# Start-up rework: joint weight and x tensors, chunked first loads, reordered first products and first three tiles

A Trainium2 kernel in raw Bass, reviewed for correctness before it was run.

## The reference

~~~python
import numpy as np
import jax
import jax.numpy as jnp
def _softmax(x, axis=-1):
    return jax.nn.softmax(x, axis=axis)
def _gelu(x):
    return jax.nn.gelu(x, approximate=True)
def _silu(x):
    return jax.nn.silu(x)
def _sigmoid(x):
    return jax.nn.sigmoid(x)
def _layernorm(x, axis=-1, eps=1e-05):
    m = jnp.mean(x, axis=axis, keepdims=True)
    v = jnp.var(x, axis=axis, keepdims=True)
    return (x - m) / jnp.sqrt(v + eps)
def _scatter_add(tgt, idx, src, axis=0):
    return tgt.at[idx].add(src)
def _segment_sum(src, seg, n):
    return jax.ops.segment_sum(src, seg, n)
kernel_name = 'mk_cond_resid_d1_seqx_r8_9592f3'
def setup_inputs(seed: int=0):
    np.random.seed(seed)
    _w = jnp.asarray
    def _rec_inputs():
        import jax
        import jax.numpy as jnp
        _rk = jax.random.key(seed)
        x = -0.000125 + 0.9999 * jax.random.normal(jax.random.fold_in(_rk, 1), (64, 32, 512), jnp.float32)
        _lenS = 32 - jax.random.randint(jax.random.fold_in(_rk, 7), (64,), 0, max(1, 32 // 4) + 1, jnp.int32)
        _lenS2 = 32 - jax.random.randint(jax.random.fold_in(_rk, 8), (64,), 0, max(1, 32 // 4) + 1, jnp.int32)
        itok_B_0_7 = jax.random.randint(jax.random.fold_in(_rk, 11), (64,), 0, 8, jnp.int32)
        return (x, itok_B_0_7)
    x, itok_B_0_7 = _rec_inputs()
    def _L0_cond_setup():
        import jax, jax.numpy as jnp
        import numpy as np
        TOP_K = 2
        LANG_BIAS = 5.0
        SCALING = 32.0 / 16.0
        LANGUAGE_PAD_ID = -1
        key = jax.random.key(seed)
        ks = jax.random.split(key, 6)
        B, T, D, O, E, R = (4, 256, 512, 512, 8, 16)
        x = jax.random.normal(ks[0], (B, T, D), dtype=jnp.float32)
        language_ids = jax.random.randint(ks[1], (B,), 0, E).astype(jnp.int64)
        W = jax.random.normal(ks[2], (O, D), dtype=jnp.float32) * (1.0 / np.sqrt(D))
        Wr = jax.random.normal(ks[3], (E, D), dtype=jnp.float32) * (1.0 / np.sqrt(D))
        A = jax.random.normal(ks[4], (E, R, D), dtype=jnp.float32) * (1.0 / np.sqrt(D))
        Bm = jax.random.normal(ks[5], (O, R), dtype=jnp.float32) * 0.0
        Bm = jnp.broadcast_to(Bm, (E, O, R)) + jax.random.normal(ks[5], (E, O, R), dtype=jnp.float32) * 0.02
        return {'x': x, 'language_ids': language_ids, 'W': W, 'Wr': Wr, 'A': A, 'B': Bm}
    _L0_cond_all = _L0_cond_setup()
    _L0_cond_in = {k: v for k, v in _L0_cond_all.items() if k in ('W', 'Wr', 'A', 'B')}
    del _L0_cond_all
    return {'x': x, 'itok_B_0_7': itok_B_0_7, 'L0_cond_W': _L0_cond_in['W'], 'L0_cond_Wr': _L0_cond_in['Wr'], 'L0_cond_A': _L0_cond_in['A'], 'L0_cond_B': _L0_cond_in['B']}
def reference(x, itok_B_0_7, L0_cond_W, L0_cond_Wr, L0_cond_A, L0_cond_B):
    import jax
    import jax.numpy as jnp
    def _L0_cond_ref(x, language_ids, W, Wr, A, B):
        import jax, jax.numpy as jnp
        import numpy as np
        TOP_K = 2
        LANG_BIAS = 5.0
        SCALING = 32.0 / 16.0
        LANGUAGE_PAD_ID = -1
        base = jnp.einsum('btd,od->bto', x, W)
        E = Wr.shape[0]
        logits = jnp.einsum('btd,ed->bte', x.astype(jnp.float32), Wr.astype(jnp.float32))
        expert_targets = language_ids
        valid = expert_targets >= 0
        tgt = jnp.where(valid, expert_targets, 0)
        bias = jax.nn.one_hot(tgt, E, dtype=logits.dtype) * LANG_BIAS
        bias = jnp.where(valid[:, None], bias, 0.0)
        logits = logits + bias[:, None, :]
        topw, topi = jax.lax.top_k(logits, TOP_K)
        weights = jax.nn.softmax(topw, axis=-1)
        gates = jnp.sum(jax.nn.one_hot(topi, E, dtype=weights.dtype) * weights[..., None], axis=-2)
        gates = gates.astype(x.dtype)
        h = jnp.einsum('btd,erd->bter', x, A)
        lora_out = jnp.einsum('bter,bte,eor->bto', h, gates, B)
        return base + SCALING * lora_out
    x = x + _L0_cond_ref(x, itok_B_0_7, L0_cond_W, L0_cond_Wr, L0_cond_A, L0_cond_B)
    return x
_drawn_inputs = setup_inputs
def setup_inputs(seed=0):
    import zlib
    import numpy as np
    out = dict(_drawn_inputs(seed))
    spreads = {}
    factors = {'L0_cond_Wr': 5.002}
    for name, (base, spread) in spreads.items():
        noise = np.random.default_rng([zlib.crc32(name.encode()), seed]).standard_normal(out[name].shape)
        drawn = base * np.exp(spread * noise) if base else spread * noise
        out[name] = jnp.asarray(drawn.astype(out[name].dtype))
    for name, factor in factors.items():
        out[name] = (out[name] * factor).astype(out[name].dtype)
    return out
~~~

## The kernel before

This version passed the check below.

~~~python
import concourse.bass as bass
from concourse import mybir
from contextlib import ExitStack
FP32 = mybir.dt.float32
FP32R = mybir.dt.float32r
BF16 = mybir.dt.bfloat16
I32 = mybir.dt.int32
U32 = mybir.dt.uint32
ALU = mybir.AluOpType
ACT = mybir.ActivationFunctionType
P = 128
SEQS, SEQ_LEN, D = 64, 32, 512
O = 512
E, R = 8, 16
TOKENS = SEQS * SEQ_LEN
TILES = TOKENS // P
KC = D // P
BANK = 512
ER = E * R
BASE = O // 2
REST = O - BASE
HEADS = REST + ER + E
SLOTS = 3
LANG_BIAS = 5.0
SCALING = 2.0
WARM_UP = 8
PEELED = (0, 1)
HALVES = (slice(0, D // 2), slice(D // 2, D))
GROUPS = 4
GROUPED = GROUPS * SLOTS
def cond_resid_program(nc: bass.Bass, xT: bass.AP, x: bass.AP, ids: bass.AP, w_heads: bass.AP,
                       w_base: bass.AP, b: bass.AP, out: bass.AP):
    ctx = ExitStack()
    with ctx:
        def sb(name, shape, dt=FP32):
            return ctx.enter_context(nc.sbuf_tensor(name, shape, dt))
        def ps(name):
            return ctx.enter_context(nc.psum_tensor(name, [P, BANK], FP32))
        def sem(name):
            return ctx.enter_context(nc.semaphore(name))
        xT_sb = sb("xT_sb", [P, TILES, KC * P])
        x_sb = sb("x_sb", [P, TILES, D])
        out_sb = sb("out_sb", [P, TILES, O])
        wh_sb = sb("wh_sb", [P, KC, HEADS])
        wh_hi = sb("wh_hi", [P, KC, HEADS], FP32R)
        wh_lo = sb("wh_lo", [P, KC, HEADS], FP32R)
        wb_sb = sb("wb_sb", [P, KC, BASE])
        wb_hi = sb("wb_hi", [P, KC, BASE], FP32R)
        wb_lo = sb("wb_lo", [P, KC, BASE], FP32R)
        b_sb = sb("b_sb", [ER, O])
        b_hi = sb("b_hi", [ER, O], FP32R)
        b_lo = sb("b_lo", [ER, O], FP32R)
        ids_sb = sb("ids_sb", [P, 1], I32)
        expert = sb("expert", [P, E], I32)
        bias = sb("bias", [P, E])
        ident = sb("ident", [P, P])
        zeros = sb("zeros", [P, P // 2])
        x_hi = [sb(f"x_hi{s}", [P, KC * P], FP32R) for s in range(SLOTS)]
        x_lo = [sb(f"x_lo{s}", [P, KC * P], FP32R) for s in range(SLOTS)]
        gh = [sb(f"gh{s}", [P, ER]) for s in range(SLOTS)]
        ghT_hi = [sb(f"ghT_hi{s}", [ER, P], FP32R) for s in range(SLOTS)]
        ghT_lo = [sb(f"ghT_lo{s}", [ER, P], FP32R) for s in range(SLOTS)]
        logits = sb("logits", [P, E])
        top = sb("top", [P, E])
        top_at = sb("top_at", [P, E], U32)
        top_atf = sb("top_atf", [P, 2])
        e2 = sb("e2", [P, 1])
        den = sb("den", [P, 1])
        rden = sb("rden", [P, 1])
        second = sb("second", [P, E])
        gate = sb("gate", [P, E])
        base_ps = [ps(f"base_ps{s}") for s in range(SLOTS)]
        heads_ps = [ps(f"heads_ps{s}") for s in range(SLOTS)]
        ghT_ps = ps("ghT_ps")
        warm_ps = ps("warm_ps")
        xT_first = [[sem(f"xT_first{t}_{h}") for h in range(2)] for t in PEELED]
        xT_third = sem("xT_third")
        xT_group = sem("xT_group")
        x_group = sem("x_group")
        xT_last = sem("xT_last")
        x_last = sem("x_last")
        wh_landed = [sem(f"wh_landed{k}") for k in range(KC)]
        wb_landed = [sem(f"wb_landed{k}") for k in range(KC)]
        b_landed = sem("b_landed")
        ids_landed = sem("ids_landed")
        out_stored = sem("out_stored")
        zeros_made = sem("zeros_made")
        ident_zeroed = sem("ident_zeroed")
        ident_made = sem("ident_made")
        expert_made = sem("expert_made")
        bias_made = sem("bias_made")
        wh_hi_made = sem("wh_hi_made")
        wh_lo_made = sem("wh_lo_made")
        wb_hi_made = sem("wb_hi_made")
        wb_lo_made = sem("wb_lo_made")
        b_hi_made = sem("b_hi_made")
        b_lo_made = sem("b_lo_made")
        half_hi_made = sem("half_hi_made")
        half_lo_made = sem("half_lo_made")
        x_hi_made = sem("x_hi_made")
        x_lo_made = sem("x_lo_made")
        heads_done = sem("heads_done")
        base_done = sem("base_done")
        logits_made = sem("logits_made")
        top_made = sem("top_made")
        top_at_made = sem("top_at_made")
        top_atf_made = sem("top_atf_made")
        e2_made = sem("e2_made")
        den_made = sem("den_made")
        rden_made = sem("rden_made")
        second_made = sem("second_made")
        gate_made = sem("gate_made")
        gh_made = sem("gh_made")
        transposed = sem("transposed")
        ghT_hi_made = sem("ghT_hi_made")
        ghT_lo_made = sem("ghT_lo_made")
        lora_heads_done = sem("lora_heads_done")
        lora_base_done = sem("lora_base_done")
        heads_read = sem("heads_read")
        out_made = sem("out_made")
        block = ctx.enter_context(nc.Block())
        @block.sync
        def _(sp):
            def load(dst, src, t, n, landed):
                sp.dma_start(dst[:, bass.ds(t, n), :], src[:, bass.ds(t, n), :]).then_inc(landed, 16)
            def store(t, n):
                sp.dma_start(out[:, bass.ds(t, n), :], out_sb[:, bass.ds(t, n), :]).then_inc(out_stored, 16)
            def load_half(t, h):
                sp.dma_start(xT_sb[:, t, HALVES[h]], xT[:, t, HALVES[h]]).then_inc(xT_first[t][h], 16)
            def load_weights(k):
                sp.dma_start(wh_sb[:, k, :], w_heads[:, k, :]).then_inc(wh_landed[k], 16)
                sp.dma_start(wb_sb[:, k, :], w_base[:, k, :]).then_inc(wb_landed[k], 16)
            load_half(0, 0)
            load_half(1, 0)
            load_weights(1)
            load_half(0, 1)
            load_half(1, 1)
            load_weights(2)
            load_weights(3)
            load(xT_sb, xT, 2, 1, xT_third)
            sp.dma_start(ids_sb[:, :], ids.rearrange("(s a) o -> s a o", a=1)
                         .to_broadcast([SEQS, P // SEQS, 1])).then_inc(ids_landed, 16)
            sp.dma_start(b_sb[:, :], b).then_inc(b_landed, 16)
            load(xT_sb, xT, 3, SLOTS, xT_group)
            load(x_sb, x, 0, SLOTS, x_group)
            with sp.Fori(0, GROUPS - 2) as g:
                sp.wait_ge(xT_group, 16 * g + 16)
                sp.wait_ge(x_group, 16 * g + 16)
                load(xT_sb, xT, SLOTS * g + 3 + SLOTS, SLOTS, xT_group)
                load(x_sb, x, SLOTS * g + SLOTS, SLOTS, x_group)
            sp.wait_ge(x_group, 16 * (GROUPS - 1))
            load(x_sb, x, GROUPED - SLOTS, SLOTS, x_group)
            load(xT_sb, xT, GROUPED, TILES - GROUPED, xT_last)
            load(x_sb, x, GROUPED, TILES - GROUPED, x_last)
            with sp.Fori(0, GROUPS) as g:
                sp.wait_ge(out_made, SLOTS * g + SLOTS)
                store(SLOTS * g, SLOTS)
            for t in range(GROUPED, TILES - 1):
                sp.wait_ge(out_made, t + 1)
                store(t, 1)
            sp.wait_ge(heads_read, TILES)
            sp.dma_start(out[:, TILES - 1, BASE:O], out_sb[:, TILES - 1, BASE:O]).then_inc(out_stored, 16)
            sp.wait_ge(out_made, TILES)
            sp.dma_start(out[:, TILES - 1, 0:BASE], out_sb[:, TILES - 1, 0:BASE]).then_inc(out_stored, 16)
            sp.wait_ge(out_stored, 16 * (GROUPS + TILES - 1 - GROUPED + 2))
        @block.gpsimd
        def _(pool):
            nc.gpsimd.memset(zeros[:, :], 0.0).then_inc(zeros_made, 1)
            nc.gpsimd.memset(ident[:, :], 0.0).then_inc(ident_zeroed, 1)
            nc.gpsimd.iota(expert[:, :], pattern=[[1, E]], base=0, channel_multiplier=0).then_inc(expert_made, 1)
            pool.wait_ge(ident_zeroed, 1)
            nc.gpsimd.affine_select(out=ident[:, :], in_=ident[:, :], compare_op=ALU.not_equal, fill=1.0, base=0,
                                    pattern=[[-1, P]], channel_multiplier=1).then_inc(ident_made, 1)
            def x_lower(t, s):
                pool.wait_ge(x_hi_made, t - 1)
                nc.gpsimd.tensor_tensor(x_lo[s][:, :], xT_sb[:, t, :], x_hi[s][:, :].bitcast(FP32),
                                        ALU.subtract).then_inc(x_lo_made, 1)
            for h, half in enumerate(HALVES):
                for t in PEELED:
                    pool.wait_ge(half_hi_made, 2 * h + t + 1)
                    nc.gpsimd.tensor_tensor(x_lo[t][:, half], xT_sb[:, t, half], x_hi[t][:, half].bitcast(FP32),
                                            ALU.subtract).then_inc(half_lo_made, 1)
            with pool.Fori(0, GROUPS) as g:
                for j in range(2, 2 + SLOTS):
                    x_lower(SLOTS * g + j, j % SLOTS)
            for t in range(2 + GROUPED, TILES):
                x_lower(t, t % SLOTS)
        @block.scalar
        def _(act):
            def half_upper(t, h):
                act.wait_ge(xT_first[t][h], 16)
                nc.scalar.activation(x_hi[t][:, HALVES[h]], xT_sb[:, t, HALVES[h]],
                                     ACT.Copy).then_inc(half_hi_made, 1)
            def x_upper(t, s, landed, count):
                act.wait_ge(landed, count)
                if not (isinstance(t, int) and t < SLOTS):
                    act.wait_ge(base_done, t - SLOTS + 1)
                nc.scalar.activation(x_hi[s][:, :], xT_sb[:, t, :], ACT.Copy).then_inc(x_hi_made, 1)
            def ghT_upper(t, s):
                act.wait_ge(transposed, t + 1)
                nc.scalar.activation(ghT_hi[s][:, :], ghT_ps[:, 0:P], ACT.Copy).then_inc(ghT_hi_made, 1)
            def exponential(t):
                act.wait_ge(top_made, t + 1)
                nc.scalar.activation(e2[:, :], top[:, 0:1], ACT.Exp, scale=-1.0,
                                     bias=top[:, 1:2]).then_inc(e2_made, 1)
            def weights_upper(k):
                act.wait_ge(wh_landed[k], 16)
                nc.scalar.activation(wh_hi[:, k, :], wh_sb[:, k, :], ACT.Copy).then_inc(wh_hi_made, 1)
                act.wait_ge(wb_landed[k], 16)
                nc.scalar.activation(wb_hi[:, k, :], wb_sb[:, k, :], ACT.Copy).then_inc(wb_hi_made, 1)
            act.dma_start(wh_sb[:, 0, :], w_heads[:, 0, :]).then_inc(wh_landed[0], 16)
            act.dma_start(wb_sb[:, 0, :], w_base[:, 0, :]).then_inc(wb_landed[0], 16)
            half_upper(0, 0)
            weights_upper(0)
            half_upper(1, 0)
            weights_upper(1)
            half_upper(0, 1)
            half_upper(1, 1)
            weights_upper(2)
            weights_upper(3)
            x_upper(2, 2, xT_third, 16)
            exponential(0)
            act.wait_ge(b_landed, 16)
            nc.scalar.activation(b_hi[:, :], b_sb[:, :], ACT.Copy, scale=SCALING).then_inc(b_hi_made, 1)
            def step(t, j, landed, count):
                x_upper(t + 1, (j + 1) % SLOTS, landed, count)
                ghT_upper(t - 1, (j - 1) % SLOTS)
                exponential(t)
            exponential(1)
            ghT_upper(0, 0)
            with act.Fori(0, GROUPS - 1) as g:
                for j in range(2, 2 + SLOTS):
                    step(SLOTS * g + j, j, xT_group, 16 * g + 16)
            for t in range(GROUPED - 1, TILES - 1):
                step(t, t, xT_last, 16)
            exponential(TILES - 1)
            ghT_upper(TILES - 2, (TILES - 2) % SLOTS)
            ghT_upper(TILES - 1, (TILES - 1) % SLOTS)
        @block.vector
        def _(dve):
            def ghT_lower(t, s):
                dve.wait_ge(ghT_hi_made, t + 1)
                nc.vector.tensor_tensor(ghT_lo[s][:, :], ghT_ps[:, 0:P], ghT_hi[s][:, :].bitcast(FP32),
                                        ALU.subtract).then_inc(ghT_lo_made, 1)
            def best_two(t, s):
                dve.wait_ge(heads_done, t + 1)
                nc.vector.tensor_tensor(logits[:, :], heads_ps[s][:, HEADS - E:HEADS], bias[:, :],
                                        ALU.add).then_inc(logits_made, 1)
                dve.wait_ge(bias_made, 1)
                dve.wait_ge(logits_made, t + 1)
                nc.vector.max(top[:, :], logits[:, :]).then_inc(top_made, 1)
                dve.wait_ge(bias_made, 1)
                dve.wait_ge(top_made, t + 1)
                nc.vector.max_index(top_at[:, :], top[:, :], logits[:, :]).then_inc(top_at_made, 1)
                dve.wait_ge(top_at_made, t + 1)
                nc.vector.tensor_copy(top_atf[:, :], top_at[:, 0:2]).then_inc(top_atf_made, 1)
                dve.wait_ge(e2_made, t + 1)
                nc.vector.tensor_scalar(den[:, :], e2[:, :], 1.0, None, ALU.add).then_inc(den_made, 1)
            def gates(t):
                dve.wait_ge(top_atf_made, t + 1)
                nc.vector.tensor_scalar(second[:, :], expert[:, :], top_atf[:, 1:2], e2[:, :],
                                        ALU.is_equal, ALU.mult).then_inc(second_made, 1)
                dve.wait_ge(den_made, t + 1)
                nc.vector.reciprocal(rden[:, :], den[:, :]).then_inc(rden_made, 1)
                dve.wait_ge(second_made, t + 1)
                nc.vector.scalar_tensor_tensor(gate[:, :], expert[:, :], top_atf[:, 0:1], second[:, :],
                                               ALU.is_equal, ALU.add).then_inc(gate_made, 1)
            def gated(t, s):
                dve.wait_ge(rden_made, t + 1)
                dve.wait_ge(gate_made, t + 1)
                nc.vector.scalar_tensor_tensor(
                    gh[s][:, :].rearrange("p (e r) -> p e r", r=R),
                    heads_ps[s][:, REST:REST + ER].rearrange("p (e r) -> p e r", r=R), rden[:, :],
                    gate[:, :].rearrange("p (e a) -> p e a", a=1).to_broadcast([P, E, R]),
                    ALU.mult, ALU.mult).then_inc(gh_made, 1)
            def out_rest(t, s, landed, count):
                dve.wait_ge(lora_heads_done, t + 1)
                dve.wait_ge(landed, count)
                nc.vector.tensor_tensor(out_sb[:, t, BASE:O], heads_ps[s][:, 0:REST], x_sb[:, t, BASE:O],
                                        ALU.add).then_inc(heads_read, 1)
            def out_base(t, s):
                dve.wait_ge(lora_base_done, t + 1)
                nc.vector.tensor_tensor(out_sb[:, t, 0:BASE], base_ps[s][:, 0:BASE], x_sb[:, t, 0:BASE],
                                        ALU.add).then_inc(out_made, 1)
            def step(t, j, landed, count):
                s, before = j % SLOTS, (j - 1) % SLOTS
                ghT_lower(t - 1, before)
                best_two(t, s)
                gates(t)
                gated(t, s)
                out_rest(t - 1, before, landed, count)
                out_base(t - 1, before)
            for k in range(KC):
                dve.wait_ge(wh_hi_made, k + 1)
                nc.vector.tensor_tensor(wh_lo[:, k, :], wh_sb[:, k, :], wh_hi[:, k, :].bitcast(FP32),
                                        ALU.subtract).then_inc(wh_lo_made, 1)
                dve.wait_ge(wb_hi_made, k + 1)
                nc.vector.tensor_tensor(wb_lo[:, k, :], wb_sb[:, k, :], wb_hi[:, k, :].bitcast(FP32),
                                        ALU.subtract).then_inc(wb_lo_made, 1)
            dve.wait_ge(expert_made, 1)
            dve.wait_ge(ids_landed, 16)
            nc.vector.tensor_scalar(bias[:, :], expert[:, :], ids_sb[:, :], LANG_BIAS, ALU.is_equal,
                                    ALU.mult).then_inc(bias_made, 1)
            dve.wait_ge(bias_made, 1)
            best_two(0, 0)
            gates(0)
            gated(0, 0)
            dve.wait_ge(b_hi_made, 1)
            nc.vector.scalar_tensor_tensor(b_lo[:, :], b_sb[:, :], SCALING, b_hi[:, :].bitcast(FP32), ALU.mult,
                                           ALU.subtract).then_inc(b_lo_made, 1)
            best_two(1, 1)
            gates(1)
            gated(1, 1)
            ghT_lower(0, 0)
            out_rest(0, 0, x_group, 16)
            out_base(0, 0)
            step(2, 2, x_group, 16)
            step(3, 3, x_group, 16)
            with dve.Fori(1, GROUPS) as g:
                for j in range(1, 1 + SLOTS):
                    step(SLOTS * g + j, j, x_group, 16 * g + 16)
            for t in range(GROUPED + 1, TILES - 2):
                step(t, t, x_last, 16)
            t0, t1, t2 = range(TILES - 3, TILES)
            s0, s1, s2 = t0 % SLOTS, t1 % SLOTS, t2 % SLOTS
            ghT_lower(t0, s0)
            best_two(t1, s1)
            gates(t1)
            gated(t1, s1)
            out_rest(t0, s0, x_last, 16)
            out_base(t0, s0)
            best_two(t2, s2)
            gates(t2)
            ghT_lower(t1, s1)
            gated(t2, s2)
            out_rest(t1, s1, x_last, 16)
            out_base(t1, s1)
            ghT_lower(t2, s2)
            out_rest(t2, s2, x_last, 16)
            out_base(t2, s2)
        @block.tensor
        def _(pe):
            def product(dst, s, ws, k, n):
                xs = x_lo if n == 2 else x_hi
                return nc.tensor.matmul(dst, xs[s][:, k * P:(k + 1) * P], ws[n % 2][:, k, :],
                                        start=(k == 0 and n == 0), stop=(k == KC - 1 and n == 2))
            def heads(s, chunks):
                for k in chunks:
                    for n in range(3):
                        last = product(heads_ps[s][:, 0:HEADS], s, (wh_hi, wh_lo), k, n)
                return last
            def base(s, chunks):
                for k in chunks:
                    for n in range(3):
                        last = product(base_ps[s][:, 0:BASE], s, (wb_hi, wb_lo), k, n)
                return last
            def transpose(t, s):
                pe.wait_ge(gh_made, t + 1)
                nc.tensor.transpose(ghT_ps[:, 0:P], gh[s][:, :], ident[:, :]).then_inc(transposed, 1)
            def lora(t, s):
                halves = ((heads_ps[s][:, 0:REST], slice(BASE, O), lora_heads_done),
                          (base_ps[s][:, 0:BASE], slice(0, BASE), lora_base_done))
                pe.wait_ge(ghT_hi_made, t + 1)
                for bs in (b_hi, b_lo):
                    for dst, cols, _ in halves:
                        nc.tensor.matmul(dst, ghT_hi[s][:, :], bs[:, cols], start=False, stop=False,
                                         skip_group_check=True)
                pe.wait_ge(ghT_lo_made, t + 1)
                for dst, cols, done in halves:
                    nc.tensor.matmul(dst, ghT_lo[s][:, :], b_hi[:, cols], start=False, stop=True,
                                     skip_group_check=True).then_inc(done, 1)
            def tile_ready(t):
                pe.wait_ge(x_hi_made, t - 1)
                pe.wait_ge(x_lo_made, t - 1)
                if not (isinstance(t, int) and t < SLOTS):
                    pe.wait_ge(out_made, t - SLOTS + 1)
            def step(t, j):
                s, before = j % SLOTS, (j - 1) % SLOTS
                tile_ready(t)
                heads(s, (0, 1, 2))
                transpose(t - 1, before)
                heads(s, (3,)).then_inc(heads_done, 1)
                base(s, (0, 1, 2))
                lora(t - 1, before)
                base(s, (3,)).then_inc(base_done, 1)
            zero_columns = zeros[:, :].bitcast(BF16)
            def warm(times):
                for _ in range(times):
                    nc.tensor.matmul(warm_ps[:, :], zero_columns,
                                     zero_columns.rearrange("p (a c) -> p a c", a=1).to_broadcast([P, BANK // P, P]),
                                     start=True, stop=True)
            def first_heads(t, k):
                half = 2 * (k // (KC // 2)) + t
                pe.wait_ge(half_hi_made, half + 1)
                pe.wait_ge(wh_hi_made, k + 1)
                product(heads_ps[t][:, 0:HEADS], t, (wh_hi, wh_lo), k, 0)
                pe.wait_ge(wh_lo_made, k + 1)
                product(heads_ps[t][:, 0:HEADS], t, (wh_hi, wh_lo), k, 1)
                pe.wait_ge(half_lo_made, half + 1)
                return product(heads_ps[t][:, 0:HEADS], t, (wh_hi, wh_lo), k, 2)
            def first_base(t, k):
                pe.wait_ge(wb_hi_made, k + 1)
                pe.wait_ge(wb_lo_made, k + 1)
                return base(t, (k,))
            pe.wait_ge(zeros_made, 1)
            warm(WARM_UP)
            for k in range(KC - 1):
                for t in PEELED:
                    first_heads(t, k)
                    if k == 0:
                        warm(1)
                    first_base(t, k)
            for t in PEELED:
                first_heads(t, KC - 1).then_inc(heads_done, 1)
            for t in PEELED:
                first_base(t, KC - 1).then_inc(base_done, 1)
            tile_ready(2)
            heads(2, range(KC)).then_inc(heads_done, 1)
            pe.wait_ge(ident_made, 1)
            transpose(0, 0)
            base(2, (0, 1))
            pe.wait_ge(b_lo_made, 1)
            lora(0, 0)
            base(2, (2,))
            transpose(1, 1)
            base(2, (3,)).then_inc(base_done, 1)
            tile_ready(3)
            heads(0, (0,))
            lora(1, 1)
            heads(0, (1, 2))
            transpose(2, 2)
            heads(0, (3,)).then_inc(heads_done, 1)
            base(0, (0, 1, 2))
            lora(2, 2)
            base(0, (3,)).then_inc(base_done, 1)
            with pe.Fori(0, GROUPS - 1) as g:
                for j in range(4, 4 + SLOTS):
                    step(SLOTS * g + j, j)
            for t in range(GROUPED + 1, TILES - 2):
                step(t, t)
            t0, t1, t2 = range(TILES - 3, TILES)
            s0, s1, s2 = t0 % SLOTS, t1 % SLOTS, t2 % SLOTS
            tile_ready(t1)
            heads(s1, (0, 1, 2))
            transpose(t0, s0)
            heads(s1, (3,)).then_inc(heads_done, 1)
            tile_ready(t2)
            heads(s2, (0, 1))
            lora(t0, s0)
            heads(s2, (2, 3)).then_inc(heads_done, 1)
            base(s1, range(KC)).then_inc(base_done, 1)
            transpose(t1, s1)
            base(s2, (0, 1))
            lora(t1, s1)
            base(s2, (2,))
            transpose(t2, s2)
            base(s2, (3,)).then_inc(base_done, 1)
            lora(t2, s2)
def kernel(x, itok_B_0_7, L0_cond_W, L0_cond_Wr, L0_cond_A, L0_cond_B):
    import numpy as np
    import concourse.bacc as bacc
    from concourse.bass_utils import run_bass_kernel_spmd
    x, W, Wr, A, B = (np.asarray(a) for a in (x, L0_cond_W, L0_cond_Wr, L0_cond_A, L0_cond_B))
    tokens = x.reshape(P, TILES, KC, P)
    heads = np.concatenate([W[BASE:], A.reshape(ER, D), Wr]).reshape(HEADS, KC, P)
    arrays = {
        "in_xT": np.ascontiguousarray(tokens.transpose(3, 1, 2, 0)).reshape(P, TILES, KC * P),
        "in_x": np.ascontiguousarray(tokens).reshape(P, TILES, D),
        "in_ids": np.ascontiguousarray(np.asarray(itok_B_0_7).reshape(SEQS, 1)),
        "in_w_heads": np.ascontiguousarray(heads.transpose(2, 1, 0)),
        "in_w_base": np.ascontiguousarray(W[:BASE].reshape(BASE, KC, P).transpose(2, 1, 0)),
        "in_b": np.ascontiguousarray(B.transpose(0, 2, 1)).reshape(ER, O),
    }
    nc = bacc.Bacc("TRN2", target_bir_lowering=False, num_devices=1)
    args = [nc.dram_tensor(name, a.shape, mybir.dt.from_np(a.dtype), kind="ExternalInput").ap()
            for name, a in arrays.items()]
    args.append(nc.dram_tensor("out", (P, TILES, O), FP32, kind="ExternalOutput").ap())
    cond_resid_program(nc, *args)
    r = run_bass_kernel_spmd(nc, [arrays], core_ids=[0])
    return r.results[0]["out"].reshape(SEQS, SEQ_LEN, O)
~~~

## The change

The rework shortens the time before the first useful matmul. The two weight tensors become one of 648 columns, and tiles 0 and 1 are loaded, rounded and split together in four contraction chunks. In chunks 0 to 2 the tensor engine then waits for each operand part only before the first partial products that use it, alternating between the two tiles. The id load moves to the GpSimd queue, the B split runs earlier, and the first transposes and LoRA products are placed so that tile 3 can use the ordinary `step`.

~~~diff
--- before.py
+++ after.py
@@ -22,15 +22,15 @@
 HEADS = REST + ER + E
 SLOTS = 3
 LANG_BIAS = 5.0
 SCALING = 2.0
-WARM_UP = 8
-PEELED = (0, 1)
-HALVES = (slice(0, D // 2), slice(D // 2, D))
+WARM_UP = 6
+WIDTH = HEADS + BASE
+FIRST = (0, 1)
 GROUPS = 4
 GROUPED = GROUPS * SLOTS
-def cond_resid_program(nc: bass.Bass, xT: bass.AP, x: bass.AP, ids: bass.AP, w_heads: bass.AP,
-                       w_base: bass.AP, b: bass.AP, out: bass.AP):
+def cond_resid_program(nc: bass.Bass, xT: bass.AP, x: bass.AP, ids: bass.AP, w: bass.AP,
+                       b: bass.AP, out: bass.AP):
     ctx = ExitStack()
     with ctx:
         def sb(name, shape, dt=FP32):
             return ctx.enter_context(nc.sbuf_tensor(name, shape, dt))
@@ -40,24 +40,21 @@
             return ctx.enter_context(nc.semaphore(name))
         xT_sb = sb("xT_sb", [P, TILES, KC * P])
         x_sb = sb("x_sb", [P, TILES, D])
         out_sb = sb("out_sb", [P, TILES, O])
-        wh_sb = sb("wh_sb", [P, KC, HEADS])
-        wh_hi = sb("wh_hi", [P, KC, HEADS], FP32R)
-        wh_lo = sb("wh_lo", [P, KC, HEADS], FP32R)
-        wb_sb = sb("wb_sb", [P, KC, BASE])
-        wb_hi = sb("wb_hi", [P, KC, BASE], FP32R)
-        wb_lo = sb("wb_lo", [P, KC, BASE], FP32R)
+        w_sb = sb("w_sb", [P, KC, WIDTH])
+        w_hi = sb("w_hi", [P, KC, WIDTH], FP32R)
+        w_lo = sb("w_lo", [P, KC, WIDTH], FP32R)
         b_sb = sb("b_sb", [ER, O])
         b_hi = sb("b_hi", [ER, O], FP32R)
         b_lo = sb("b_lo", [ER, O], FP32R)
         ids_sb = sb("ids_sb", [P, 1], I32)
         expert = sb("expert", [P, E], I32)
         bias = sb("bias", [P, E])
         ident = sb("ident", [P, P])
         zeros = sb("zeros", [P, P // 2])
-        x_hi = [sb(f"x_hi{s}", [P, KC * P], FP32R) for s in range(SLOTS)]
-        x_lo = [sb(f"x_lo{s}", [P, KC * P], FP32R) for s in range(SLOTS)]
+        x_hi = sb("x_hi", [P, SLOTS, KC * P], FP32R)
+        x_lo = sb("x_lo", [P, SLOTS, KC * P], FP32R)
         gh = [sb(f"gh{s}", [P, ER]) for s in range(SLOTS)]
         ghT_hi = [sb(f"ghT_hi{s}", [ER, P], FP32R) for s in range(SLOTS)]
         ghT_lo = [sb(f"ghT_lo{s}", [ER, P], FP32R) for s in range(SLOTS)]
         logits = sb("logits", [P, E])
@@ -72,32 +69,31 @@
         base_ps = [ps(f"base_ps{s}") for s in range(SLOTS)]
         heads_ps = [ps(f"heads_ps{s}") for s in range(SLOTS)]
         ghT_ps = ps("ghT_ps")
         warm_ps = ps("warm_ps")
-        xT_first = [[sem(f"xT_first{t}_{h}") for h in range(2)] for t in PEELED]
+        x_chunk = [sem(f"x_chunk{k}") for k in range(KC)]
         xT_third = sem("xT_third")
         xT_group = sem("xT_group")
         x_group = sem("x_group")
         xT_last = sem("xT_last")
         x_last = sem("x_last")
-        wh_landed = [sem(f"wh_landed{k}") for k in range(KC)]
-        wb_landed = [sem(f"wb_landed{k}") for k in range(KC)]
+        wh_landed = sem("wh_landed")
+        wb_landed = sem("wb_landed")
+        w_landed = [sem(f"w_landed{k}") for k in range(1, KC)]
         b_landed = sem("b_landed")
         ids_landed = sem("ids_landed")
         out_stored = sem("out_stored")
         zeros_made = sem("zeros_made")
         ident_zeroed = sem("ident_zeroed")
         ident_made = sem("ident_made")
         expert_made = sem("expert_made")
         bias_made = sem("bias_made")
-        wh_hi_made = sem("wh_hi_made")
-        wh_lo_made = sem("wh_lo_made")
-        wb_hi_made = sem("wb_hi_made")
-        wb_lo_made = sem("wb_lo_made")
+        w_hi_made = sem("w_hi_made")
+        w_lo_made = sem("w_lo_made")
         b_hi_made = sem("b_hi_made")
         b_lo_made = sem("b_lo_made")
-        half_hi_made = sem("half_hi_made")
-        half_lo_made = sem("half_lo_made")
+        chunk_hi_made = sem("chunk_hi_made")
+        chunk_lo_made = sem("chunk_lo_made")
         x_hi_made = sem("x_hi_made")
         x_lo_made = sem("x_lo_made")
         heads_done = sem("heads_done")
         base_done = sem("base_done")
@@ -117,31 +113,26 @@
         lora_heads_done = sem("lora_heads_done")
         lora_base_done = sem("lora_base_done")
         heads_read = sem("heads_read")
         out_made = sem("out_made")
+        heads_cols, base_cols, all_cols = slice(0, HEADS), slice(HEADS, WIDTH), slice(0, WIDTH)
+        chunks = [slice(k * P, (k + 1) * P) for k in range(KC)]
         block = ctx.enter_context(nc.Block())
         @block.sync
         def _(sp):
             def load(dst, src, t, n, landed):
                 sp.dma_start(dst[:, bass.ds(t, n), :], src[:, bass.ds(t, n), :]).then_inc(landed, 16)
             def store(t, n):
                 sp.dma_start(out[:, bass.ds(t, n), :], out_sb[:, bass.ds(t, n), :]).then_inc(out_stored, 16)
-            def load_half(t, h):
-                sp.dma_start(xT_sb[:, t, HALVES[h]], xT[:, t, HALVES[h]]).then_inc(xT_first[t][h], 16)
-            def load_weights(k):
-                sp.dma_start(wh_sb[:, k, :], w_heads[:, k, :]).then_inc(wh_landed[k], 16)
-                sp.dma_start(wb_sb[:, k, :], w_base[:, k, :]).then_inc(wb_landed[k], 16)
-            load_half(0, 0)
-            load_half(1, 0)
-            load_weights(1)
-            load_half(0, 1)
-            load_half(1, 1)
-            load_weights(2)
-            load_weights(3)
+            def load_chunk(k):
+                sp.dma_start(xT_sb[:, 0:2, chunks[k]], xT[:, 0:2, chunks[k]]).then_inc(x_chunk[k], 16)
+            load_chunk(0)
+            sp.dma_start(w_sb[:, 0, base_cols], w[:, 0, base_cols]).then_inc(wb_landed, 16)
+            for k in range(1, KC):
+                load_chunk(k)
+                sp.dma_start(w_sb[:, k, :], w[:, k, :]).then_inc(w_landed[k - 1], 16)
+            sp.dma_start(b_sb[:, :], b).then_inc(b_landed, 16)
             load(xT_sb, xT, 2, 1, xT_third)
-            sp.dma_start(ids_sb[:, :], ids.rearrange("(s a) o -> s a o", a=1)
-                         .to_broadcast([SEQS, P // SEQS, 1])).then_inc(ids_landed, 16)
-            sp.dma_start(b_sb[:, :], b).then_inc(b_landed, 16)
             load(xT_sb, xT, 3, SLOTS, xT_group)
             load(x_sb, x, 0, SLOTS, x_group)
             with sp.Fori(0, GROUPS - 2) as g:
                 sp.wait_ge(xT_group, 16 * g + 16)
@@ -165,64 +156,60 @@
             sp.wait_ge(out_stored, 16 * (GROUPS + TILES - 1 - GROUPED + 2))
         @block.gpsimd
         def _(pool):
             nc.gpsimd.memset(zeros[:, :], 0.0).then_inc(zeros_made, 1)
+            pool.dma_start(ids_sb[:, :], ids.rearrange("(s a) o -> s a o", a=1)
+                           .to_broadcast([SEQS, P // SEQS, 1])).then_inc(ids_landed, 16)
             nc.gpsimd.memset(ident[:, :], 0.0).then_inc(ident_zeroed, 1)
             nc.gpsimd.iota(expert[:, :], pattern=[[1, E]], base=0, channel_multiplier=0).then_inc(expert_made, 1)
             pool.wait_ge(ident_zeroed, 1)
             nc.gpsimd.affine_select(out=ident[:, :], in_=ident[:, :], compare_op=ALU.not_equal, fill=1.0, base=0,
                                     pattern=[[-1, P]], channel_multiplier=1).then_inc(ident_made, 1)
             def x_lower(t, s):
                 pool.wait_ge(x_hi_made, t - 1)
-                nc.gpsimd.tensor_tensor(x_lo[s][:, :], xT_sb[:, t, :], x_hi[s][:, :].bitcast(FP32),
+                nc.gpsimd.tensor_tensor(x_lo[:, s, :], xT_sb[:, t, :], x_hi[:, s, :].bitcast(FP32),
                                         ALU.subtract).then_inc(x_lo_made, 1)
-            for h, half in enumerate(HALVES):
-                for t in PEELED:
-                    pool.wait_ge(half_hi_made, 2 * h + t + 1)
-                    nc.gpsimd.tensor_tensor(x_lo[t][:, half], xT_sb[:, t, half], x_hi[t][:, half].bitcast(FP32),
-                                            ALU.subtract).then_inc(half_lo_made, 1)
+            for k in range(KC):
+                pool.wait_ge(chunk_hi_made, k + 1)
+                nc.gpsimd.tensor_tensor(x_lo[:, 0:2, chunks[k]], xT_sb[:, 0:2, chunks[k]],
+                                        x_hi[:, 0:2, chunks[k]].bitcast(FP32), ALU.subtract).then_inc(chunk_lo_made, 1)
             with pool.Fori(0, GROUPS) as g:
                 for j in range(2, 2 + SLOTS):
                     x_lower(SLOTS * g + j, j % SLOTS)
             for t in range(2 + GROUPED, TILES):
                 x_lower(t, t % SLOTS)
         @block.scalar
         def _(act):
-            def half_upper(t, h):
-                act.wait_ge(xT_first[t][h], 16)
-                nc.scalar.activation(x_hi[t][:, HALVES[h]], xT_sb[:, t, HALVES[h]],
-                                     ACT.Copy).then_inc(half_hi_made, 1)
+            def chunk_upper(k):
+                act.wait_ge(x_chunk[k], 16)
+                nc.scalar.activation(x_hi[:, 0:2, chunks[k]], xT_sb[:, 0:2, chunks[k]],
+                                     ACT.Copy).then_inc(chunk_hi_made, 1)
+            def w_upper(k, cols, landed):
+                act.wait_ge(landed, 16)
+                nc.scalar.activation(w_hi[:, k, cols], w_sb[:, k, cols], ACT.Copy).then_inc(w_hi_made, 1)
             def x_upper(t, s, landed, count):
                 act.wait_ge(landed, count)
                 if not (isinstance(t, int) and t < SLOTS):
                     act.wait_ge(base_done, t - SLOTS + 1)
-                nc.scalar.activation(x_hi[s][:, :], xT_sb[:, t, :], ACT.Copy).then_inc(x_hi_made, 1)
+                nc.scalar.activation(x_hi[:, s, :], xT_sb[:, t, :], ACT.Copy).then_inc(x_hi_made, 1)
             def ghT_upper(t, s):
                 act.wait_ge(transposed, t + 1)
                 nc.scalar.activation(ghT_hi[s][:, :], ghT_ps[:, 0:P], ACT.Copy).then_inc(ghT_hi_made, 1)
             def exponential(t):
                 act.wait_ge(top_made, t + 1)
                 nc.scalar.activation(e2[:, :], top[:, 0:1], ACT.Exp, scale=-1.0,
                                      bias=top[:, 1:2]).then_inc(e2_made, 1)
-            def weights_upper(k):
-                act.wait_ge(wh_landed[k], 16)
-                nc.scalar.activation(wh_hi[:, k, :], wh_sb[:, k, :], ACT.Copy).then_inc(wh_hi_made, 1)
-                act.wait_ge(wb_landed[k], 16)
-                nc.scalar.activation(wb_hi[:, k, :], wb_sb[:, k, :], ACT.Copy).then_inc(wb_hi_made, 1)
-            act.dma_start(wh_sb[:, 0, :], w_heads[:, 0, :]).then_inc(wh_landed[0], 16)
-            act.dma_start(wb_sb[:, 0, :], w_base[:, 0, :]).then_inc(wb_landed[0], 16)
-            half_upper(0, 0)
-            weights_upper(0)
-            half_upper(1, 0)
-            weights_upper(1)
-            half_upper(0, 1)
-            half_upper(1, 1)
-            weights_upper(2)
-            weights_upper(3)
+            act.dma_start(w_sb[:, 0, heads_cols], w[:, 0, heads_cols]).then_inc(wh_landed, 16)
+            chunk_upper(0)
+            w_upper(0, heads_cols, wh_landed)
+            w_upper(0, base_cols, wb_landed)
+            for k in range(1, KC):
+                chunk_upper(k)
+                w_upper(k, all_cols, w_landed[k - 1])
+            act.wait_ge(b_landed, 16)
+            nc.scalar.activation(b_hi[:, :], b_sb[:, :], ACT.Copy, scale=SCALING).then_inc(b_hi_made, 1)
             x_upper(2, 2, xT_third, 16)
             exponential(0)
-            act.wait_ge(b_landed, 16)
-            nc.scalar.activation(b_hi[:, :], b_sb[:, :], ACT.Copy, scale=SCALING).then_inc(b_hi_made, 1)
             def step(t, j, landed, count):
                 x_upper(t + 1, (j + 1) % SLOTS, landed, count)
                 ghT_upper(t - 1, (j - 1) % SLOTS)
                 exponential(t)
@@ -289,30 +276,31 @@
                 gates(t)
                 gated(t, s)
                 out_rest(t - 1, before, landed, count)
                 out_base(t - 1, before)
-            for k in range(KC):
-                dve.wait_ge(wh_hi_made, k + 1)
-                nc.vector.tensor_tensor(wh_lo[:, k, :], wh_sb[:, k, :], wh_hi[:, k, :].bitcast(FP32),
-                                        ALU.subtract).then_inc(wh_lo_made, 1)
-                dve.wait_ge(wb_hi_made, k + 1)
-                nc.vector.tensor_tensor(wb_lo[:, k, :], wb_sb[:, k, :], wb_hi[:, k, :].bitcast(FP32),
-                                        ALU.subtract).then_inc(wb_lo_made, 1)
+            def w_lower(k, cols, count):
+                dve.wait_ge(w_hi_made, count)
+                nc.vector.tensor_tensor(w_lo[:, k, cols], w_sb[:, k, cols], w_hi[:, k, cols].bitcast(FP32),
+                                        ALU.subtract).then_inc(w_lo_made, 1)
+            w_lower(0, heads_cols, 1)
+            w_lower(0, base_cols, 2)
+            for k in range(1, KC):
+                w_lower(k, all_cols, k + 2)
             dve.wait_ge(expert_made, 1)
             dve.wait_ge(ids_landed, 16)
             nc.vector.tensor_scalar(bias[:, :], expert[:, :], ids_sb[:, :], LANG_BIAS, ALU.is_equal,
                                     ALU.mult).then_inc(bias_made, 1)
             dve.wait_ge(bias_made, 1)
+            dve.wait_ge(b_hi_made, 1)
+            nc.vector.scalar_tensor_tensor(b_lo[:, :], b_sb[:, :], SCALING, b_hi[:, :].bitcast(FP32), ALU.mult,
+                                           ALU.subtract).then_inc(b_lo_made, 1)
             best_two(0, 0)
             gates(0)
             gated(0, 0)
-            dve.wait_ge(b_hi_made, 1)
-            nc.vector.scalar_tensor_tensor(b_lo[:, :], b_sb[:, :], SCALING, b_hi[:, :].bitcast(FP32), ALU.mult,
-                                           ALU.subtract).then_inc(b_lo_made, 1)
             best_two(1, 1)
+            ghT_lower(0, 0)
             gates(1)
             gated(1, 1)
-            ghT_lower(0, 0)
             out_rest(0, 0, x_group, 16)
             out_base(0, 0)
             step(2, 2, x_group, 16)
             step(3, 3, x_group, 16)
@@ -339,21 +327,26 @@
             out_rest(t2, s2, x_last, 16)
             out_base(t2, s2)
         @block.tensor
         def _(pe):
-            def product(dst, s, ws, k, n):
+            def product(dst, s, cols, k, n):
                 xs = x_lo if n == 2 else x_hi
-                return nc.tensor.matmul(dst, xs[s][:, k * P:(k + 1) * P], ws[n % 2][:, k, :],
+                ws = w_lo if n == 1 else w_hi
+                return nc.tensor.matmul(dst, xs[:, s, chunks[k]], ws[:, k, cols],
                                         start=(k == 0 and n == 0), stop=(k == KC - 1 and n == 2))
-            def heads(s, chunks):
-                for k in chunks:
+            def heads_product(s, k, n):
+                return product(heads_ps[s][:, 0:HEADS], s, heads_cols, k, n)
+            def base_product(s, k, n):
+                return product(base_ps[s][:, 0:BASE], s, base_cols, k, n)
+            def heads(s, ks):
+                for k in ks:
                     for n in range(3):
-                        last = product(heads_ps[s][:, 0:HEADS], s, (wh_hi, wh_lo), k, n)
+                        last = heads_product(s, k, n)
                 return last
-            def base(s, chunks):
-                for k in chunks:
+            def base(s, ks):
+                for k in ks:
                     for n in range(3):
-                        last = product(base_ps[s][:, 0:BASE], s, (wb_hi, wb_lo), k, n)
+                        last = base_product(s, k, n)
                 return last
             def transpose(t, s):
                 pe.wait_ge(gh_made, t + 1)
                 nc.tensor.transpose(ghT_ps[:, 0:P], gh[s][:, :], ident[:, :]).then_inc(transposed, 1)
@@ -388,52 +381,61 @@
                 for _ in range(times):
                     nc.tensor.matmul(warm_ps[:, :], zero_columns,
                                      zero_columns.rearrange("p (a c) -> p a c", a=1).to_broadcast([P, BANK // P, P]),
                                      start=True, stop=True)
-            def first_heads(t, k):
-                half = 2 * (k // (KC // 2)) + t
-                pe.wait_ge(half_hi_made, half + 1)
-                pe.wait_ge(wh_hi_made, k + 1)
-                product(heads_ps[t][:, 0:HEADS], t, (wh_hi, wh_lo), k, 0)
-                pe.wait_ge(wh_lo_made, k + 1)
-                product(heads_ps[t][:, 0:HEADS], t, (wh_hi, wh_lo), k, 1)
-                pe.wait_ge(half_lo_made, half + 1)
-                return product(heads_ps[t][:, 0:HEADS], t, (wh_hi, wh_lo), k, 2)
-            def first_base(t, k):
-                pe.wait_ge(wb_hi_made, k + 1)
-                pe.wait_ge(wb_lo_made, k + 1)
-                return base(t, (k,))
             pe.wait_ge(zeros_made, 1)
             warm(WARM_UP)
-            for k in range(KC - 1):
-                for t in PEELED:
-                    first_heads(t, k)
-                    if k == 0:
-                        warm(1)
-                    first_base(t, k)
-            for t in PEELED:
-                first_heads(t, KC - 1).then_inc(heads_done, 1)
-            for t in PEELED:
-                first_base(t, KC - 1).then_inc(base_done, 1)
+            pe.wait_ge(chunk_hi_made, 1)
+            pe.wait_ge(w_hi_made, 1)
+            for t in FIRST:
+                heads_product(t, 0, 0)
+            pe.wait_ge(w_hi_made, 2)
+            for t in FIRST:
+                base_product(t, 0, 0)
+            pe.wait_ge(w_lo_made, 1)
+            for t in FIRST:
+                heads_product(t, 0, 1)
+            pe.wait_ge(chunk_lo_made, 1)
+            for t in FIRST:
+                heads_product(t, 0, 2)
+                base_product(t, 0, 2)
+            pe.wait_ge(w_lo_made, 2)
+            for t in FIRST:
+                base_product(t, 0, 1)
+            for k in range(1, KC - 1):
+                pe.wait_ge(chunk_hi_made, k + 1)
+                pe.wait_ge(w_hi_made, k + 2)
+                for t in FIRST:
+                    heads_product(t, k, 0)
+                    base_product(t, k, 0)
+                pe.wait_ge(chunk_lo_made, k + 1)
+                for t in FIRST:
+                    heads_product(t, k, 2)
+                    base_product(t, k, 2)
+                pe.wait_ge(w_lo_made, k + 2)
+                for t in FIRST:
+                    heads_product(t, k, 1)
+                    base_product(t, k, 1)
+            pe.wait_ge(chunk_hi_made, KC)
+            pe.wait_ge(w_hi_made, KC + 1)
+            pe.wait_ge(chunk_lo_made, KC)
+            pe.wait_ge(w_lo_made, KC + 1)
+            for t in FIRST:
+                heads(t, (KC - 1,)).then_inc(heads_done, 1)
+            for t in FIRST:
+                base(t, (KC - 1,)).then_inc(base_done, 1)
             tile_ready(2)
-            heads(2, range(KC)).then_inc(heads_done, 1)
+            heads(2, (0, 1))
             pe.wait_ge(ident_made, 1)
             transpose(0, 0)
-            base(2, (0, 1))
+            heads(2, (2, 3)).then_inc(heads_done, 1)
+            base(2, (0,))
             pe.wait_ge(b_lo_made, 1)
             lora(0, 0)
-            base(2, (2,))
             transpose(1, 1)
-            base(2, (3,)).then_inc(base_done, 1)
-            tile_ready(3)
-            heads(0, (0,))
+            base(2, (1, 2, 3)).then_inc(base_done, 1)
             lora(1, 1)
-            heads(0, (1, 2))
-            transpose(2, 2)
-            heads(0, (3,)).then_inc(heads_done, 1)
-            base(0, (0, 1, 2))
-            lora(2, 2)
-            base(0, (3,)).then_inc(base_done, 1)
+            step(3, 3)
             with pe.Fori(0, GROUPS - 1) as g:
                 for j in range(4, 4 + SLOTS):
                     step(SLOTS * g + j, j)
             for t in range(GROUPED + 1, TILES - 2):
@@ -461,15 +463,14 @@
     import concourse.bacc as bacc
     from concourse.bass_utils import run_bass_kernel_spmd
     x, W, Wr, A, B = (np.asarray(a) for a in (x, L0_cond_W, L0_cond_Wr, L0_cond_A, L0_cond_B))
     tokens = x.reshape(P, TILES, KC, P)
-    heads = np.concatenate([W[BASE:], A.reshape(ER, D), Wr]).reshape(HEADS, KC, P)
+    weights = np.concatenate([W[BASE:], A.reshape(ER, D), Wr, W[:BASE]]).reshape(WIDTH, KC, P)
     arrays = {
         "in_xT": np.ascontiguousarray(tokens.transpose(3, 1, 2, 0)).reshape(P, TILES, KC * P),
         "in_x": np.ascontiguousarray(tokens).reshape(P, TILES, D),
         "in_ids": np.ascontiguousarray(np.asarray(itok_B_0_7).reshape(SEQS, 1)),
-        "in_w_heads": np.ascontiguousarray(heads.transpose(2, 1, 0)),
-        "in_w_base": np.ascontiguousarray(W[:BASE].reshape(BASE, KC, P).transpose(2, 1, 0)),
+        "in_w": np.ascontiguousarray(weights.transpose(2, 1, 0)),
         "in_b": np.ascontiguousarray(B.transpose(0, 2, 1)).reshape(ER, O),
     }
     nc = bacc.Bacc("TRN2", target_bir_lowering=False, num_devices=1)
     args = [nc.dram_tensor(name, a.shape, mybir.dt.from_np(a.dtype), kind="ExternalInput").ap()
~~~

## The check

The check is the build for the chip, then a run in the instruction-level simulator with its race detector on. The run must end, and the outputs must be finite and agree with the reference within bounds. The ways it can end:

A. it passes
B. a data race: two accesses to the same memory (SBUF, PSUM or DRAM) that nothing orders, a PSUM bank conflict among them
C. a semaphore race: a wait that different increments can meet, or an increment or clear that is not ordered with a wait and can change what the wait sees
D. deadlock or hang: instructions wait on each other for ever, whether the build finds the cycle, the simulator stops, or the run times out
E. NaN or inf turns up in an output or on the way
F. wrong values: finite, but they differ from the reference by more than the check allows
G. a read of memory that was never written or still holds another tile's data, or an access out of bounds
H. the build refuses the kernel: no space, an operand or instruction that the hardware rules do not allow, or a check of the builder such as low-precision accumulation
I. the chip stops the program with an error

## The review, before the run

**Weights.** `w_sb[:, 0, heads_cols]` arrives on the Activation queue and `w_sb[:, 0, base_cols]` on SP. They cover disjoint columns, 0–391 and 392–647, and each has its own semaphore. Chunks 1–3 use `w_landed[k - 1]`.
- `w_hi_made` counts heads0=1, base0=2, then k+2, ending at 5. `w_lower` waits for 1, 2 and `k + 2`, so `w_lo_made` follows the same numbering.
- The tensor engine waits for `w_hi_made` 1 and 2, then `k + 2`, then `KC + 1` = 5. Its `w_lo_made` waits are 1, 2, k+2 and 5. Each product that reads `w_lo` comes after its count.

**x_hi and x_lo for tiles 0 and 1.** `chunk_upper(k)` waits for `x_chunk[k]`, and GpSimd waits for `chunk_hi_made` k+1. The tensor engine waits for both chunk counts before the products that use them. The access `[:, 0:2, chunks[k]]` is strided, so a detector working on bounding ranges would see chunk 1 of slot 0 overlap chunk 0 of slot 1. The bytes are disjoint. The earlier passing version already had unordered, interleaved strided stores to `out`, which suggests exact footprints.

**Slot reuse.** `x_upper(3)` overwrites slot 0 after `base_done` ≥ 1. That increment is on tile 0's last base matmul, after all its heads matmuls and after `chunk_lo_made` 4. `x_lower(3)` waits for `x_hi_made` 2, which inherits that order. Tile 4 and slot 1 work the same way with count 2. Slot 2 has no earlier user.

**Accumulation.** Each of the eight PSUM tensors fills one bank. In each `base_ps` and `heads_ps` bank `start` is set only on k=0, n=0, which is issued first there. The order 0, 2, 1 inside chunks 0–2 changes rounding only. Chunk 3 runs through `heads`/`base` in order 0, 1, 2, so `stop` falls last. The interleaved groups never share a bank.

**ghT_ps, the place that deserves the least trust.** The new PE order is:
- `transpose(0)`, `heads(2, (2, 3))`, `base(2, (0,))`, `lora(0)`
- `transpose(1)`, `base(2, (1, 2, 3))`, `lora(1)`, `step(3, 3)`

`lora(0)` waits for `ghT_hi_made` 1 and `ghT_lo_made` 1, so both readers of `ghT_ps` are done before `transpose(1)` writes. `lora(1)` likewise protects `transpose(2)` inside `step(3, 3)`.

**Cycles.**
- `ghT_lower(0)` now follows `best_two(1)` and needs ACT's `ghT_upper(0)`.
- `ghT_upper(0)` comes after `exponential(1)`, which needs `top_made` 2. DVE produces that inside `best_two(1)`, before it waits for `e2_made` 2.
- `heads_done` 2 precedes `transpose(0)`, so `lora(0)` is reachable. `gated(1)` then releases `transpose(1)`.
- ACT's `x_upper(3)` needs only `base_done` 1 and `xT_group` 16 before `ghT_upper(1)`.
- `step(3, 3)` needs `x_hi_made` 2, `x_lo_made` 2 and `out_made` 1. `out_base(0)` needs only `lora(0)`.
- `b_hi` precedes `x_upper(2)` on ACT and depends only on loads, so the earlier `b_lo` wait on DVE is met.

**PSUM readers.** `lora(0)` and `lora(1)` write heads banks whose readers `best_two` and `gated` finished before `gh_made` 1 and 2. Tile 3 restarts slot 0 after `out_made` 1, which follows `out_rest(0)` on DVE.

**DVE scratch.** `e2` is rewritten for tile 2 only after `top_made` 3, past `gates(1)`. `gate`, `second`, `den` and `top` keep their earlier waits.

**Ids on GpSimd.** This is a plain int32 DMA with no cast. It has its own semaphore, which DVE waits on at 16 before building `bias`.

**Layout.** The host order `W[BASE:]`, A, `Wr`, `W[:BASE]` matches `heads_cols` and `base_cols`. The argument order matches the program signature. `n == 1` selects `w_lo` and `n == 2` selects `x_lo`, as before.

**Space and build.** SBUF use is about 150 KiB per partition, and semaphores are fewer than before. The bitcasts to FP32 are between 4-byte types, all operands start at partition 0, and the widths of the heads and base products are still 392 and 256.

**Numerics.** The three-term split is unchanged. Only summation order moves, at fp32 rounding level, so a top-2 flip needs a near tie.

Chances: A 87%, B 5%, C 1%, D 2%, E 0.5%, F 1.5%, G 1%, H 1.5%, I 0.5%.

Forecast: A

## The result

The version passed the check. It also gave the right result on a Trainium2 chip.

## Why

The version passed, and the places examined below are held by waits, by matching moves on two engines, by disjoint bytes or by separate banks. No run with a part left out is shown, so the slips below are read from the code and were not run.

**The single bank `ghT_ps`.** The tensor engine writes it in `transpose(t, s)`. ACT reads it in `ghT_upper` and DVE reads it in `ghT_lower`.
- In the new order `lora(0, 0)` stands before `transpose(1, 1)`, and `lora(1, 1)` before `step(3, 3)`, which holds the transpose of tile 2.
- `lora` waits for `pe.wait_ge(ghT_hi_made, t + 1)` and `pe.wait_ge(ghT_lo_made, t + 1)`, so both readers of a tile are done before the next transpose writes.
- The two readers do not meet either, because `ghT_lower` starts with `dve.wait_ge(ghT_hi_made, t + 1)`.
- With `transpose(1, 1)` above `lora(0, 0)`, this direct wait would be gone. Only `gh_made` 2 and DVE's own order would stand between `ghT_lower(0, 0)` and the overwrite.

**The new place of `ghT_lower(0, 0)` on DVE.** It now follows `best_two(1, 1)`.
- On ACT, `exponential(1)` stands before `ghT_upper(0, 0)` and waits for `top_made` 2. That count is made inside `best_two(1, 1)`.
- One line higher, `ghT_lower(0, 0)` would stand before `best_two(1, 1)` on DVE and wait for `ghT_hi_made` 1. ACT would then sit in `exponential(1)`, waiting for a count that DVE makes only later. That is a deadlock.

**The earlier B split.** On DVE, `dve.wait_ge(b_hi_made, 1)` now stands before `best_two(0, 0)`.
- The change also moves the ACT copy into `b_hi` ahead of `exponential(0)`.
- Had only the DVE part moved, ACT would wait in `exponential(0)` for `top_made` 1 before reaching `b_hi`. DVE would wait for `b_hi` before making `top_made` 1.

**Merged weight counters.** Chunk 0 gives two increments and chunks 1 to 3 give one each, so `w_hi_made` and `w_lo_made` end at 5.
- The waits are 1, 2, `k + 2` and `KC + 1`, which are correct for each operand.
- A leftover `k + 1` would let the products of chunk 1 pass at count 2, before that chunk's weights were split.

**Joint `x_hi` and `x_lo`.** `chunk_upper(1)` on ACT is not ordered against products of chunk 0.
- Their bytes are disjoint, although the strided spans interleave over slots 0 and 1. The detector raised nothing.
- Slot 0 is rewritten for tile 3 only after `act.wait_ge(base_done, t - SLOTS + 1)`, count 1. That increment is on the last base product of tile 0, which comes after all heads products of tiles 0 and 1 and after the wait for `chunk_lo_made` 4.

**Accumulation.** `start=(k == 0 and n == 0)` is true once per group, and that product is issued first into its bank. The PSUM page of the Trainium skill says such a product clears the written bits of the whole bank in the quadrants it touches. The open groups of tiles 0 and 1 therefore need separate banks, and `base_ps` and `heads_ps` give each group its own. Issuing `n == 2` before `n == 0` would have let the later `start` discard that term.

**Layout.** The host concatenation `W[BASE:]`, A, `Wr`, `W[:BASE]` matches the slices at 0, `HEADS` and `WIDTH`.

The evidence does not settle whether the start became faster. It also does not show how close the outputs came to the bounds.

## On a chip

The check counts a PSUM bank conflict as a data race, and none was raised. The PSUM page of the Trainium skill describes such a collision on a chip as an error status, mostly with wrong data. The chip result was also right here. How many runs that covers, and at what speed, rests on nothing shown.

## The review in hindsight

The forecast was right. The deciding steps were the `ghT_ps` paragraph, which found `lora(0)` between the two transposes, and the "Cycles" list. That list followed `ghT_lower(0)` to `ghT_upper(0)`, then to `exponential(1)`, and back to `top_made` 2 inside `best_two(1)`. It also paired the moved `b_lo` wait with the moved `b_hi` copy; the first of these, moved alone, would have deadlocked.

The doubt about strided spans was closed by analogy with the stores to `out`; the pass now bears it out.

One statement is too wide: "The order 0, 2, 1 inside chunks 0–2". In chunk 0 the heads products run 0, 1, 2, since the `w_lo_made` 1 wait comes before the `chunk_lo_made` 1 wait. Only the base products of chunk 0, and both kinds in chunks 1 and 2, run 0, 2, 1. The conclusion is unaffected, because n=0 is first everywhere.

## What to carry to other kernels

When a step that waits is moved up on one engine, walk the other engine's queue to the instruction that signals it, and check that nothing ahead of that instruction waits for work the first engine has yet to do. When several semaphores are merged into one counter, recount every wait with the uneven first part included. When accumulating products are reordered, check that the one with the start flag is still issued first in its bank and that open groups that each have a start flag in the same quadrants keep separate banks.
